# A change to a kernel

A Trainium2 kernel in Tile. Each change is traced through the code before it is run; then its result is given, and at the end why.

## The reference

~~~python
import numpy as np
import jax
import jax.numpy as jnp
def _softmax(x, axis=-1):
    return jax.nn.softmax(x, axis=axis)
def _gelu(x):
    return jax.nn.gelu(x, approximate=True)
def _silu(x):
    return jax.nn.silu(x)
def _sigmoid(x):
    return jax.nn.sigmoid(x)
def _layernorm(x, axis=-1, eps=1e-05):
    m = jnp.mean(x, axis=axis, keepdims=True)
    v = jnp.var(x, axis=axis, keepdims=True)
    return (x - m) / jnp.sqrt(v + eps)
def _scatter_add(tgt, idx, src, axis=0):
    return tgt.at[idx].add(src)
def _segment_sum(src, seg, n):
    return jax.ops.segment_sum(src, seg, n)
kernel_name = 'mk_cond_resid_d2_seqx_r2_fb6e60'
def setup_inputs(seed: int=0):
    np.random.seed(seed)
    _w = jnp.asarray
    def _rec_inputs():
        import jax
        import jax.numpy as jnp
        _rk = jax.random.key(seed)
        x = -0.000125 + 0.9999 * jax.random.normal(jax.random.fold_in(_rk, 1), (8, 512, 512), jnp.float32)
        _lenS = 512 - jax.random.randint(jax.random.fold_in(_rk, 7), (8,), 0, max(1, 512 // 4) + 1, jnp.int32)
        _lenS2 = 512 - jax.random.randint(jax.random.fold_in(_rk, 8), (8,), 0, max(1, 512 // 4) + 1, jnp.int32)
        cond_1024 = -0.00493535 + 1.00056 * jax.random.normal(jax.random.fold_in(_rk, 11), (8, 512), jnp.float32)
        return (x, cond_1024)
    x, cond_1024 = _rec_inputs()
    def _L0_cond_setup():
        import jax, jax.numpy as jnp
        import numpy as np
        N, T, D, H = (64, 256, 512, 512)
        def lstm_scan(x, h0, Wx, Wh, b):
            xW = jnp.einsum('ntd,dg->ntg', x, Wx) + b
            Hdim = h0.shape[1]
            c0 = jnp.zeros_like(h0)
            def step(carry, xw_t):
                prev_h, prev_c = carry
                a = xw_t + prev_h @ Wh
                i = jax.nn.sigmoid(a[:, :Hdim])
                f = jax.nn.sigmoid(a[:, Hdim:2 * Hdim])
                o = jax.nn.sigmoid(a[:, 2 * Hdim:3 * Hdim])
                g = jnp.tanh(a[:, 3 * Hdim:])
                next_c = f * prev_c + i * g
                next_h = o * jnp.tanh(next_c)
                return ((next_h, next_c), next_h)
            _, hs = jax.lax.scan(step, (h0, c0), jnp.swapaxes(xW, 0, 1))
            return jnp.swapaxes(hs, 0, 1)
        key = jax.random.key(seed)
        k1, k2, k3, k4 = jax.random.split(key, 4)
        x = jax.random.normal(k1, (N, T, D), dtype=jnp.float32)
        h0 = jax.random.normal(k2, (N, H), dtype=jnp.float32)
        Wx = jax.random.normal(k3, (D, 4 * H), dtype=jnp.float32) / np.sqrt(D)
        Wh = jax.random.normal(k4, (H, 4 * H), dtype=jnp.float32) / np.sqrt(H)
        b = jnp.zeros((4 * H,), dtype=jnp.float32)
        return {'x': x, 'h0': h0, 'Wx': Wx, 'Wh': Wh, 'b': b}
    _L0_cond_all = _L0_cond_setup()
    _L0_cond_in = {k: v for k, v in _L0_cond_all.items() if k in ('Wx', 'Wh', 'b')}
    del _L0_cond_all
    def _L1_cond_setup():
        import jax, jax.numpy as jnp
        import numpy as np
        key = jax.random.key(seed)
        ks = jax.random.split(key, 8)
        B, L, D, N, K = (4, 2048, 512, 64, 4)
        return {'x': jax.random.normal(ks[0], (B, L, D), dtype=jnp.float32), 'conv_w': jax.random.normal(ks[1], (K, 1, D), dtype=jnp.float32) * 0.1, 'conv_b': jnp.zeros((D,), dtype=jnp.float32), 'Wp': jax.random.normal(ks[2], (D, 2 * N), dtype=jnp.float32) * (1.0 / np.sqrt(D)), 'bp': jnp.zeros((2 * N,), dtype=jnp.float32), 'Ws': jax.random.normal(ks[3], (D, N), dtype=jnp.float32) * (1.0 / np.sqrt(D)), 'bs': jnp.zeros((N,), dtype=jnp.float32), 'A_log': jax.random.normal(ks[4], (N,), dtype=jnp.float32) * 0.02, 'dt_log': jax.random.normal(ks[5], (N,), dtype=jnp.float32) * 0.02, 'Wo': jax.random.normal(ks[6], (N, D), dtype=jnp.float32) * (1.0 / np.sqrt(N)), 'bo': jnp.zeros((D,), dtype=jnp.float32)}
    _L1_cond_all = _L1_cond_setup()
    _L1_cond_in = {k: v for k, v in _L1_cond_all.items() if k in ('conv_b', 'Wp', 'bp', 'Ws', 'bs', 'A_log', 'dt_log', 'Wo', 'bo')}
    del _L1_cond_all
    return {'x': x, 'cond_1024': cond_1024, 'L0_cond_Wx': _L0_cond_in['Wx'], 'L0_cond_Wh': _L0_cond_in['Wh'], 'L0_cond_b': _L0_cond_in['b'], 'L1_cond_conv_b': _L1_cond_in['conv_b'], 'L1_cond_Wp': _L1_cond_in['Wp'], 'L1_cond_bp': _L1_cond_in['bp'], 'L1_cond_Ws': _L1_cond_in['Ws'], 'L1_cond_bs': _L1_cond_in['bs'], 'L1_cond_A_log': _L1_cond_in['A_log'], 'L1_cond_dt_log': _L1_cond_in['dt_log'], 'L1_cond_Wo': _L1_cond_in['Wo'], 'L1_cond_bo': _L1_cond_in['bo']}
def reference(x, cond_1024, L0_cond_Wx, L0_cond_Wh, L0_cond_b, L1_cond_conv_b, L1_cond_Wp, L1_cond_bp, L1_cond_Ws, L1_cond_bs, L1_cond_A_log, L1_cond_dt_log, L1_cond_Wo, L1_cond_bo):
    import jax
    import jax.numpy as jnp
    def _L0_cond_ref(x, h0, Wx, Wh, b):
        import jax, jax.numpy as jnp
        import numpy as np
        N, T, D, H = (64, 256, 512, 512)
        def lstm_scan(x, h0, Wx, Wh, b):
            xW = jnp.einsum('ntd,dg->ntg', x, Wx) + b
            Hdim = h0.shape[1]
            c0 = jnp.zeros_like(h0)
            def step(carry, xw_t):
                prev_h, prev_c = carry
                a = xw_t + prev_h @ Wh
                i = jax.nn.sigmoid(a[:, :Hdim])
                f = jax.nn.sigmoid(a[:, Hdim:2 * Hdim])
                o = jax.nn.sigmoid(a[:, 2 * Hdim:3 * Hdim])
                g = jnp.tanh(a[:, 3 * Hdim:])
                next_c = f * prev_c + i * g
                next_h = o * jnp.tanh(next_c)
                return ((next_h, next_c), next_h)
            _, hs = jax.lax.scan(step, (h0, c0), jnp.swapaxes(xW, 0, 1))
            return jnp.swapaxes(hs, 0, 1)
        return lstm_scan(x, h0, Wx, Wh, b)
    def _L1_cond_ref(x, conv_w, conv_b, Wp, bp, Ws, bs, A_log, dt_log, Wo, bo):
        import jax, jax.numpy as jnp
        import numpy as np
        B, L, D = x.shape
        K = conv_w.shape[0]
        N = Ws.shape[1]
        x_pad = jnp.pad(x, ((0, 0), (K - 1, 0), (0, 0)))
        conv = conv_b + sum((x_pad[:, k:k + L, :] * conv_w[k, 0] for k in range(K)))
        proj = conv @ Wp + bp
        B_t = jax.nn.softplus(proj[..., :N])
        C_t = jnp.tanh(proj[..., N:])
        u = x @ Ws + bs
        A = -jax.nn.softplus(A_log)
        dt = jax.nn.softplus(dt_log)
        decay = 1.0 + dt * A
        def step(state, inputs):
            u_t, b_t, c_t = inputs
            state = decay * state + dt * b_t * u_t
            return (state, c_t * state)
        init = jnp.zeros((B, N), dtype=x.dtype)
        xs = tuple((jnp.swapaxes(a, 0, 1) for a in (u, B_t, C_t)))
        _, ys = jax.lax.scan(step, init, xs, unroll=4)
        y = jnp.swapaxes(ys, 0, 1)
        return y @ Wo + bo
    x = x + _L0_cond_ref(x, cond_1024, L0_cond_Wx, L0_cond_Wh, L0_cond_b)
    x = x + _L1_cond_ref(x, cond_1024[:, None, :], L1_cond_conv_b, L1_cond_Wp, L1_cond_bp, L1_cond_Ws, L1_cond_bs, L1_cond_A_log, L1_cond_dt_log, L1_cond_Wo, L1_cond_bo)
    return x
_drawn_inputs = setup_inputs
def setup_inputs(seed=0):
    import zlib
    import numpy as np
    out = dict(_drawn_inputs(seed))
    spreads = {'L0_cond_b': (0.0, 0.1),
     'L1_cond_conv_b': (0.0, 0.1),
     'L1_cond_bp': (0.0, 0.1),
     'L1_cond_bs': (0.0, 0.1),
     'L1_cond_bo': (0.0, 0.1)}
    factors = {'L1_cond_A_log': 6.591, 'L1_cond_dt_log': 4.592}
    for name, (base, spread) in spreads.items():
        noise = np.random.default_rng([zlib.crc32(name.encode()), seed]).standard_normal(out[name].shape)
        drawn = base * np.exp(spread * noise) if base else spread * noise
        out[name] = jnp.asarray(drawn.astype(out[name].dtype))
    for name, factor in factors.items():
        out[name] = (out[name] * factor).astype(out[name].dtype)
    return out
~~~

## The kernel

This version passes the check below. Lines that stand in the diff are not repeated here, as marked.

~~~python
from contextlib import ExitStack
import concourse.bass as bass
import concourse.tile as tile
from concourse import mybir
from concourse.masks import make_identity
from concourse._compat import with_exitstack
F16 = mybir.dt.float16
F32 = mybir.dt.float32
I32 = mybir.dt.int32
AF = mybir.ActivationFunctionType
ALU = mybir.AluOpType
AX = mybir.AxisListType
PSUM = bass.MemoryType.PSUM
# ... lines 14 to 37 stand in the diff
        self.free = {i: -10 for i in range(len(banks))}
    def add(self, eng, fn, deps=(), after=-1, gap=1, take=None, give=None, cost=1):
        k = self.n
        self.n += 1
        self.q[eng].append((k, fn, tuple(d for d in deps if d is not None), after, gap, take, give, cost))
        return k
    def _try(self, eng, step):
        q = self.q[eng]
        if not q:
            return 0
        k, fn, deps, after, gap, take, give, cost = q[0]
        if step is not None and step <= after:
            return 0
        for d in deps:
            if d not in self.done or (step is not None and self.done[d] + gap > step):
                return 0
        if take is not None:
            ok = [i for i, f in self.free.items() if step is None or f < step]
            if not ok:
                return 0
            i = min(ok, key=lambda i: self.free[i])
            take["i"], take["b"] = i, self.banks[i]
            del self.free[i]
        q.pop(0)
        fn()
        self.done[k] = -10 if step is None else step
        if give is not None:
            self.free[give["i"]] = self.done[k]
# ... lines 66 to 79 stand in the diff
    NBLK = T // BLK
    l1blocks = [(i * BLK, BLK, 0) for i in range(NBLK - 1)] + [(T - 32, 16, 4), (T - 16, 8, 4), (T - 8, 8, 2)]
    v, s, pe, sp = nc.vector, nc.scalar, nc.tensor, nc.sync
    cp = ctx.enter_context(tc.tile_pool(name="cp", bufs=1))
# ... lines 84 to 95 stand in the diff
        t = cp.tile(list(src.shape), F32, name=name)
        q.dma_start(t, src)
        return t
    def load_x(n, t0=0, t1=BLK):
# ... lines 100 to 141 stand in the diff
            v.memset(gate[h][i], 0.0)
    hln2 = cp.tile([128, 1], F32, name="hln2")
    v.memset(hln2, LN2 / 2)
    half = cp.tile([128, 1], F32, name="half")
    v.memset(half, 0.5)
    def softplus_act(a, e, x):
        s.activation(e, a, AF.Exp, scale=-1.0)
        s.activation(a, a, AF.Tanh, scale=0.5, bias=hln2[0:64])
        s.activation(x, a, AF.Square, scale=-0.5, bias=half[0:64])
    def softplus_dve(a, e, x, r, p):
        return [lambda: v.tensor_scalar(p, x, SC4[4], SC4[3], op0=ALU.mult, op1=ALU.add),
                lambda: v.scalar_tensor_tensor(e, a, 1.0, e, op0=ALU.add, op1=ALU.mult),
                lambda: v.tensor_tensor(p, p, x, op=ALU.mult),
                lambda: v.scalar_tensor_tensor(p, p, SC4[2], x, op0=ALU.add, op1=ALU.mult),
                lambda: v.scalar_tensor_tensor(p, p, SC4[1], x, op0=ALU.add, op1=ALU.mult),
                lambda: v.scalar_tensor_tensor(p, p, SC4[0], e, op0=ALU.add, op1=ALU.mult),
                lambda: v.tensor_tensor(r, r, p, op=ALU.add)]
    dect = {}
    for L in sorted(set(L for _, L, _ in l1blocks)):
        dect[L] = cp.tile([64, NB, L], F32, name=f"dect{L}")
# ... lines 162 to 169 stand in the diff
    dt = sp2[3][:, 1:2]
    dec = cp.tile([64, 1], F32, name="dec")
    decay = [lambda: v.tensor_scalar(sp2[3], al2, 0.0, None, op0=ALU.max), *softplus_dve(*sp2),
             lambda: v.tensor_tensor(dec, sp2[3][:, 0:1], dt, op=ALU.mult),
# ... lines 174 to 284 stand in the diff
        last = fl.add("pl", lambda k=k: pe.matmul(bk0["b"][:, 0:1], wp[:, k], cb[:, k:k + 1], start=k == 0, stop=k == 3),
                      take=bk0 if k == 0 else None)
    fl.add("al", lambda: s.activation(bpc, bk0["b"][:, 0:1], AF.Identity, bias=bp), deps=(last,), gap=0, give=bk0)
# ... lines 288 to 306 stand in the diff
        N = L * NB
        A = t0 + L - 1
        X, Xp = x2b[i % 3], x2b[(i + 2) % 3]
        H0 = 7 * NB
        Lp = l1blocks[i - 1][1] if i else 0
        p1 = hist[-1] if i else {}
        p2 = hist[-2] if i > 1 else {}
        me = {}
# ... lines 315 to 321 stand in the diff
            halo = fl.add("al", lambda: s.activation(X[:, :, 0:H0], Xp[:, :, Lp * NB:Lp * NB + H0], AF.Copy),
                          deps=(p1["x2"], free), after=A)
        x2 = []
# ... lines 325 to 331 stand in the diff
        cvd = {}
        for j in range(8):
            for k in range(pk, 4):
                def f(k=k, j=j):
                    src = X[:, k, j * NB:j * NB + N]
                    if j:
                        v.scalar_tensor_tensor(cv[:, k, 0:N], src, cond[:, k, j:j + 1], cv[:, k, 0:N],
                                               op0=ALU.mult, op1=ALU.add)
                    elif pk:
                        s.activation(cv[:, k, 0:N], src, AF.Copy, scale=cond[:, k, 0:1])
                    else:
                        s.activation(cv[:, k, 0:N], src, AF.Identity, bias=cb[:, k:k + 1], scale=cond[:, k, 0:1])
                deps = (halo, x2[k], p1.get("proj")) if j == 0 else (cvd[k],) if j == 1 else ()
                cvd[k] = fl.add("dve" if j else "al", f, after=A, deps=deps, cost=cost)
        bk = {}
        for k in range(4):
            def f(k=k, bk=bk):
                pe.matmul(bk["b"][0:64, 0:N], ws[:, k], X[:, k, H0:H0 + N], start=k == 0, stop=k == 3)
            last = fl.add("pl", f, deps=(x2[k], p2.get("u")), after=A, take=bk if k == 0 else None, cost=unit)
        fl.add("al", lambda bk=bk: s.activation(u[:, 0:N], bk["b"][0:64, 0:N], AF.Identity, bias=bs),
               deps=(last,), gap=0, give=bk)
        bk = {}
        mms = [(wpj[:, j, k], X[:, k, j * NB:j * NB + N], (halo, x2[k])) for k in range(pk) for j in range(8)]
        mms += [(wp[:, k], cv[:, k, 0:N], (cvd[k],)) for k in range(pk, 4)]
        for m, (w_, r_, deps) in enumerate(mms):
            def f(m=m, w_=w_, r_=r_, bk=bk):
                pe.matmul(bk["b"][:, 0:N], w_, r_, start=m == 0, stop=m == len(mms) - 1)
            last = fl.add("pl", f, deps=deps, after=A, take=None if m else bk, cost=unit)
        me["proj"] = last
        b = bpc if pk else bp
        def act1(bk=bk):
            s.activation(ab[:, 0:N], bk["b"][0:64, 0:N], AF.Abs, bias=b[0:64])
            s.activation(rl[:, 0:N], bk["b"][0:64, 0:N], AF.Relu, bias=b[0:64])
        def act2(bk=bk):
            softplus_act(ab[:, 0:N], e[:, 0:N], x[:, 0:N])
            s.activation(C[:, 0:N], bk["b"][64:128, 0:N], AF.Tanh, bias=b[64:128])
        last = fl.add("al2", act1, deps=(last, p2.get("wo")), gap=0)
        last = fl.add("al2", act2, deps=(last, p1.get("y")), give=bk)
        for f in softplus_dve(ab[:, 0:N], e[:, 0:N], x[:, 0:N], rl[:, 0:N], w[:, 0:N]):
            fl.add("d2", f, deps=(last,), cost=cost)
        def tb(a):
            return a[:, 0:N].rearrange("p (t b) -> p t b", b=NB)
        def bt(a):
            return a[:, 0:N].rearrange("p (b t) -> p t b", b=NB)
        me["u"] = fl.add("d2", lambda: v.scalar_tensor_tensor(bt(e), tb(rl), dt, tb(u), op0=ALU.mult, op1=ALU.mult),
                         cost=cost)
        fl.add("d2", lambda: v.scalar_tensor_tensor(bt(e)[:, 0], carry, dec, bt(e)[:, 0],
                                                    op0=ALU.mult, op1=ALU.add), cost=0.3)
        fl.add("d2", lambda: v.tensor_tensor_scan(w[:, 0:N], dect[L].rearrange("p b t -> p (b t)"), e[:, 0:N], 0.0,
                                                  op0=ALU.mult, op1=ALU.add), cost=cost)
        fl.add("d2", lambda: v.tensor_copy(carry, bt(w)[:, L - 1]), cost=0.2)
        me["y"] = y = fl.add("d2", lambda: v.tensor_tensor(tb(C), tb(C), bt(w), op=ALU.mult), cost=cost)
        kb = min(2 * NT // N, 4)
        for k0 in range(0, 4, kb):
            bk = {}
            for k in range(k0, k0 + kb):
                def f(k=k, bk=bk):
                    pe.matmul(bk["b"][:, k % kb * N:k % kb * N + N], wo[:, k], C[:, 0:N], start=True, stop=True)
                me["wo"] = last = fl.add("pl2", f, deps=(y,), take=None if k % kb else bk, cost=unit)
            for k in range(k0, k0 + kb):
                def g(k=k, bk=bk):
                    v.scalar_tensor_tensor(o[:, k, 0:N], bk["b"][:, k % kb * N:k % kb * N + N], bo[:, k:k + 1],
                                           X[:, k, H0:H0 + N], op0=ALU.add, op1=ALU.add)
# ... lines 395 to 425 stand in the diff
            v.transpose(self.Z[:, 6:8].rearrange("p g r -> p (g r)"), self.P[:, 192:256])
        def a(self):
            o = self.o
            v.tensor_tensor(self.zp[:, 0:48].rearrange("p (g b) -> p g b", b=8),
                            self.Z[:, 0:6, o:o + 8], self.Z[:, 0:6, o + 8:o + 16], op=ALU.add)
        def b(self):
            o = self.o
# ... lines 433 to 453 stand in the diff
            v.tensor_tensor(self.hf, r8(self.G1), r8(self.tc), op=ALU.mult)
        def l(self):
# ... lines 456 to 509 stand in the diff
    dummy(TAILD)
    while nl1 < len(l1blocks):
        add_l1(nl1, *l1blocks[nl1])
        nl1 += 1
    fl.drain(("al2", "d2", "d2", "d2", "pl", "pl", "dve", "al"))
    fl.drain()
    assert not any(fl.q.values())
    ms.__exit__(None, None, None)
def layout(x, cond, Wx, Wh, b, cb, Wp, bp, Ws, bs, Al, dl, Wo, bo):
    import numpy as np
# ... lines 520 to 539 stand in the diff
    import numpy as np
    return np.ascontiguousarray(o.reshape(4, 32, 4, T, 8).transpose(4, 3, 0, 2, 1).reshape(8, T, 512))
def kernel(x, cond_1024, L0_cond_Wx, L0_cond_Wh, L0_cond_b, L1_cond_conv_b, L1_cond_Wp, L1_cond_bp,
           L1_cond_Ws, L1_cond_bs, L1_cond_A_log, L1_cond_dt_log, L1_cond_Wo, L1_cond_bo):
    import numpy as _np
    import concourse.bacc as _bacc
    import concourse.tile as _tile
    from concourse import mybir as _mybir
    from concourse.bass_utils import run_bass_kernel_spmd as _run
    ins = layout(*(_np.asarray(a) for a in (
        x, cond_1024, L0_cond_Wx, L0_cond_Wh, L0_cond_b, L1_cond_conv_b, L1_cond_Wp, L1_cond_bp,
        L1_cond_Ws, L1_cond_bs, L1_cond_A_log, L1_cond_dt_log, L1_cond_Wo, L1_cond_bo)))
    T = x.shape[1]
    nc = _bacc.Bacc("TRN2", target_bir_lowering=False, num_devices=1)
    arrays, args = {}, []
    for name, a in ins.items():
        arrays[f"in_{name}_dram"] = a
        args.append(nc.dram_tensor(f"in_{name}_dram", a.shape, _mybir.dt.from_np(a.dtype), kind="ExternalInput").ap())
    args.append(nc.dram_tensor("out_0_dram", (128, 4, T, 8), F32, kind="ExternalOutput").ap())
    with _tile.TileContext(nc) as tc:
        lstm_conv_ssm_kernel(tc, *args)
    r = _run(nc, [arrays], core_ids=[0])
    return unlayout(r.results[0]["out_0_dram"], T)
~~~

## The check

Each version is built for the chip and then run in the instruction-level simulator with its race detector on. The run must end, and the outputs must be finite and agree with the reference within bounds. A version can fail by a data race, a semaphore race, a deadlock, NaN or inf, wrong values, a read of memory that it has not written, or a refusal by the build. The simulator fills memory that was never written with NaN and refuses most reads of bytes that still belong to an earlier tile. Tile gives a tile its slot at its first write; tiles of one tag take their slots in the order in which the code first writes them, while other ready work may be reordered; a deadlock over slots is found when the kernel is built.

## Change 1, to the kernel above

~~~diff
--- before.py
+++ after.py
@@ -14,24 +14,17 @@
 NB = 8
 BLK = 32
 NT = BLK * NB
-XB = 16
-NX = XB * NB
-ZS = 128.0
 EXP1 = float(1 << 23)
-ORDER = (
-    "f TA tA aA P bA gA oA vA cA jA kA TB iA mA aB tB gB pA lA bB vB cB oB kB E jB mB iB lB pB f P f",
-    "TA tA aA gA bA TB vA aB cA oA gB tB jA kA bB vB iA oB mA pA cB lA jB kB E mB iB pB lB f")
-PE_ORDER = (((0, 0), (0, 1), (0, 2), (0, 3), (1, 0), (1, 1), (1, 2), (1, 3)),
-            ((1, 0), (1, 1), (0, 0), (0, 1), (0, 2), (0, 3), (1, 2), (1, 3)))
-PE_ROOM = (4, 8)
-LAST = 3
-DUMMY = (6, 12)
+FMAX = 65504.0
+ORDER = "TA tA aA gA bA TB vA oA aB gB cA jA tB kA bB oB vB pA mA iA jB cB lA kB pB iB mB lB f f E"
+PE_ORDER = ((0, 0), (0, 1), (1, 0), (0, 2), (0, 3), (1, 1), (1, 2), (1, 3))
+DUMMY = 8
 TAILD = 14
 LN2 = 0.6931471805599453
 SC4 = (0.50000000196943715, 0.16666578983769903, 0.10006213430882915, 0.06990354708447671, 0.07043664317052891)
 class Filler:
     def __init__(self, banks):
-        self.q = {q: [] for q in ("pe", "act", "pl2", "d2", "al2", "pl", "dve", "al", "sp")}
+        self.q = {q: [] for q in ("po", "xa", "xd", "pl2", "d2", "al2", "pl", "dve", "al", "sp")}
         self.done = {}
         self.n = 0
         self.banks = banks
@@ -66,14 +59,14 @@
         return cost
     def pop(self, eng, step):
         return self._try(eng, step)
-    def drain(self, engs=("pe", "act", "al2", "d2", "d2", "d2", "pl2", "pl2", "pl", "pl", "dve", "al", "sp"),
+    def drain(self, engs=("po", "xa", "xd", "al2", "d2", "d2", "d2", "pl2", "pl2", "pl", "pl", "dve", "al", "sp"),
               upto=None):
         def more(e):
             return self.q[e] and (upto is None or self.q[e][0][0] <= upto)
         while any([more(e) and self._try(e, None) for e in engs]):
             pass
 @with_exitstack
-def lstm_conv_ssm_kernel(ctx: ExitStack, tc: tile.TileContext, xT, condT, wx, wh, bgp, cbp, wpp, bpp,
+def lstm_conv_ssm_kernel(ctx: ExitStack, tc: tile.TileContext, xT, condT, wx, wh, brow, cbp, wpp, bpp,
                          wsp, bsp, alogp, dtlogp, wop, bop, outT):
     nc = tc.nc
     T = xT.shape[2]
@@ -84,12 +77,18 @@
     st = ctx.enter_context(tc.tile_pool(name="st", bufs=2))
     pp = ctx.enter_context(tc.tile_pool(name="pp", bufs=1, space=PSUM))
     xbuf = [cp.tile([128, 4, NT], F32, name=f"x{i}") for i in range(4)]
-    wx_sb = cp.tile([128, 4, 16, 128], F32, name="wx_sb")
-    whh = cp.tile([128, 4, 4, 512], F16, name="whh")
-    whl = cp.tile([128, 4, 4, 512], F16, name="whl")
-    xw2 = cp.tile([128, 2, XB // 2, 16, 32], F32, name="xw2")
-    xw = [cp.tile([128, XB // 2, 16, 32], F32, name="xw0"), xw2[:, 0], xw2[:, 1]]
-    wraw = xw2.rearrange("p a m g r -> p (a m g r)").rearrange("p (k q c) -> p k q c", k=4, q=4)
+    wb = [[cp.tile([128, 4, 4, 512], F16, name=f"w{m}{p}") for p in "hl"] for m in "hx"]
+    wraw = cp.tile([128, 8, 2048], F32, name="wraw")
+    def carve(slot, off, shape, parts=128):
+        n = 1
+        for d in shape:
+            n *= d
+        a = wraw[0:parts, slot, off:off + n]
+        if len(shape) == 2:
+            a = a.rearrange("p (a b) -> p a b", a=shape[0])
+        elif len(shape) == 3:
+            a = a.rearrange("p (a b c) -> p a b c", a=shape[0], b=shape[1])
+        return a
     ms = tc.manual_schedule()
     ms.__enter__()
     def const(src, name, q=sp):
@@ -100,42 +99,47 @@
         if n < NBLK:
             sp.dma_start(xbuf[n % 4][:, :, t0 * NB:t1 * NB],
                          xT[:, :, n * BLK + t0:n * BLK + t1, :].rearrange("p k t b -> p k (t b)"))
-    cond, bg = const(condT, "cond", s), const(bgp, "bg", s)
-    al2 = cp.tile([64, 2], F32, name="al2")
-    s.dma_start(al2[:, 0:1], alogp)
-    s.dma_start(al2[:, 1:2], dtlogp)
-    whc = [(k, 0, 4) for k in range(3)] + [(3, 0, 2), (3, 2, 4)]
-    for k, q0, q1 in whc:
-        sp.dma_start(wraw[:, k, q0:q1], wh[:, k, q0:q1])
-    load_x(0, 0, XB)
-    for g in range(0, 16, 4):
-        sp.dma_start(wx_sb[:, :, g:g + 4], wx[:, :, g:g + 4])
-    load_x(0, XB, BLK)
+    seq = [(m, k) for k in range(4) for m in range(2)]
+    for c, (m, k) in enumerate(seq):
+        for q in range(2):
+            sp.dma_start(wraw[:, c, 1024 * q:1024 * q + 1024],
+                         (wh, wx)[m][:, k, 2 * q:2 * q + 2].rearrange("p q c -> p (q c)"))
+        if c == 0:
+            cond = const(condT, "cond", s)
+            braw = cp.tile([64, 512], F32, name="braw")
+            nc.gpsimd.memset(braw, 0.0)
+            s.dma_start(braw[0:4], brow)
+            s.dma_start(braw[32:36], brow)
+            al2 = cp.tile([64, 2], F32, name="al2")
+            s.dma_start(al2[:, 0:1], alogp)
+            s.dma_start(al2[:, 1:2], dtlogp)
+        if c == 1:
+            load_x(0, 0, 16)
+    load_x(0, 16, BLK)
     load_x(1)
     cb, wp, bp = const(cbp, "cb"), const(wpp, "wp"), const(bpp, "bp")
     ws, bs, wo, bo = const(wsp, "ws"), const(bsp, "bs"), const(wop, "wo"), const(bop, "bo")
     hb = [cp.tile([128, 4, BLK, NB], F32, name=f"hb{i}") for i in range(2)]
     stat = [cp.tile([128, 4, 32], F16, name=f"stat{i}") for i in range(2)]
-    gate = [[cp.tile([128, 96], F32, name=f"gate{h}{i}") for i in range(2)] for h in range(2)]
+    xs = [cp.tile([128, 4, BLK // 2, 32], F16, name=f"xs{i}") for i in range(2)]
+    xc = cp.tile([128, 4, NT], F32, name="xc")
+    gate = [[cp.tile([128, 128], F32, name=f"gate{h}{i}") for i in range(2)] for h in range(2)]
     x2b = [cp.tile([128, 4, 7 * NB + NT], F32, name=f"x2b{i}") for i in range(3)]
     hpb = [[pp.tile([128, 512], F32, name=f"hp{h}{i}") for i in range(2)] for h in range(2)]
     hp = [[t[:, 0:256] for t in r] for r in hpb]
-    zp = [pp.tile([128, 96], F32, name=f"zp{i}") for i in range(2)]
+    zp = [pp.tile([128, 64], F32, name=f"zp{i}") for i in range(2)]
     fps = [pp.tile([128, 2 * NT], F32, name=f"fps{i}") for i in range(2)]
-    lps = fps[0]
     ident = cp.tile([128, 128], F32, name="ident")
     make_identity(nc, ident)
-    for t in (xw[0], *x2b):
+    bmov = cp.tile([128, 512], F16, name="bmov")
+    nc.gpsimd.memset(bmov, 0.0)
+    bst = cp.tile([128, 4, 32], F16, name="bst")
+    v.memset(bst, 0.0)
+    for j in range(2):
+        v.scalar_tensor_tensor(bst[:, :, 16 * j:16 * j + 8], ident[:, 0:4].unsqueeze(2).to_broadcast([128, 4, 8]), 2048.0,
+                               ident[:, 32:36].unsqueeze(2).to_broadcast([128, 4, 8]), op0=ALU.mult, op1=ALU.add)
+    for t in x2b:
         nc.gpsimd.memset(t, 0.0)
-    ones = cp.tile([1, 128], F32, name="ones")
-    v.memset(ones, 1.0)
-    floor = cp.tile([1, 2], F32, name="floor")
-    v.memset(floor[:, 0:1], 128.0)
-    v.memset(floor[:, 1:2], float(2.0 ** -20))
-    zst = cp.tile([128, 128], F16, name="zst")
-    zmov = cp.tile([128, 256], F16, name="zmov")
-    v.memset(zst, 0.0)
-    v.memset(zmov, 0.0)
     for i in range(2):
         v.memset(stat[i], 0.0)
         for h in range(2):
@@ -162,8 +166,6 @@
         v.memset(dect[L], 0.0)
     carry = cp.tile([64, NB], F32, name="carry")
     v.memset(carry, 0.0)
-    shm = cp.tile([128, 16], F32, name="shm")
-    v.memset(shm, 0.0)
     sp2 = [cp.tile([64, 2], F32, name=f"sp2{i}") for i in range(5)]
     s.activation(sp2[0], al2, AF.Abs)
     softplus_act(*sp2[0:3])
@@ -174,111 +176,130 @@
              lambda: v.tensor_scalar(dec, dec, -1.0, 1.0, op0=ALU.mult, op1=ALU.add)]
     for d in dect.values():
         decay.append(lambda d=d: v.tensor_scalar(d[:, :, 1:], d[:, :, 1:], dec, None, op0=ALU.add))
-    mw = cp.tile([128, 5], F32, name="mw")
-    mc = cp.tile([128, 4], F32, name="mc")
-    m2 = cp.tile([128, 2], F32, name="m2")
-    for i, (k, q0, q1) in enumerate(whc):
-        v.tensor_reduce(mw[:, i:i + 1], wraw[:, k, q0:q1].rearrange("p q c -> p (q c)"), AX.X, ALU.max,
-                        apply_absolute_value=True)
-        if i == 0:
-            for n in range(4):
-                v.tensor_reduce(mc[:, n:n + 1], cond[:, n], AX.X, ALU.max, apply_absolute_value=True)
-            v.tensor_reduce(m2[:, 1:2], mc, AX.X, ALU.max)
-    v.tensor_reduce(m2[:, 0:1], mw, AX.X, ALU.max)
+    s2 = cp.tile([128, 8, 2], F32, name="s2")
+    sq = cp.tile([128, 8], F32, name="sq")
+    SW = cp.tile([128, 8, 2], F32, name="sw")
+    SX = cp.tile([128, 8], F32, name="sx")
+    RH = cp.tile([128, 4], F32, name="rh")
+    shm = cp.tile([128, 4, 8], F32, name="shm")
+    junk = cp.tile([128, 1024], F16, name="junk")
+    wpart = lambda w, g: w.rearrange("p (q h c) -> p q h c", h=2, c=256)[:, :, :, 64 * (g == 0):64 + 192 * (g == 0)]
+    CLS = (0, 1)
+    def norm(c):
+        for q in range(2):
+            s.activation(junk, wraw[:, c, 1024 * q:1024 * q + 1024], AF.Square, accum_out=s2[:, c, q:q + 1])
+    def scales(c):
+        m, k = seq[c]
+        i = slice(c, c + 1)
+        v.tensor_tensor(sq[:, i], s2[:, c, 0:1], s2[:, c, 1:2], op=ALU.add)
+        v.tensor_single_scalar(sq.bitcast(I32)[:, i], sq.bitcast(I32)[:, i], 0x7F000000, op=ALU.bitwise_and)
+        for j in range(2):
+            v.tensor_scalar(SW.bitcast(I32)[:, c, j:j + 1], sq.bitcast(I32)[:, i], -0.5, (196 - j) * EXP1,
+                            op0=ALU.mult, op1=ALU.add)
+        v.tensor_scalar(SX.bitcast(I32)[:, i], SW.bitcast(I32)[:, c, 0:1], -1.0, 254 * EXP1, op0=ALU.mult, op1=ALU.add)
+        if m == 0:
+            v.tensor_scalar(SX[:, i], SX[:, i], 32768.0, None, op0=ALU.min)
+            v.tensor_scalar(shm[:, k], SX[:, i].to_broadcast([128, 8]), 0.5, None, op0=ALU.mult)
+            v.tensor_scalar(RH.bitcast(I32)[:, k:k + 1], SX.bitcast(I32)[:, i], -1.0, 254 * EXP1,
+                            op0=ALU.mult, op1=ALU.add)
+    def hi(eng, c, g, q=slice(0, 4)):
+        m, k = seq[c]
+        dst = wpart(wb[m][0][:, k].rearrange("p q c -> p (q c)"), g)[:, q]
+        src = wpart(wraw[:, c], g)[:, q]
+        sc = SW[:, c, 1 - g:2 - g]
+        if eng is s:
+            s.activation(dst, src, AF.Copy, scale=sc)
+        else:
+            eng.tensor_scalar(dst, src, sc, None, op0=ALU.mult)
+    def lo(c, g):
+        m, k = seq[c]
+        for h in range(2):
+            w = [wpart(wb[m][p][:, k].rearrange("p q c -> p (q c)"), g)[:, :, h] for p in range(2)]
+            v.scalar_tensor_tensor(w[1], wpart(wraw[:, c], g)[:, :, h], SW[:, c, 1 - g:2 - g], w[0],
+                                   op0=ALU.mult, op1=ALU.subtract)
+    def split(eng, c, src, dst, tmp):
+        eng.tensor_scalar(tmp, src, SX[:, c:c + 1], None, op0=ALU.mult)
+        eng.tensor_scalar(tmp, tmp, FMAX, -FMAX, op0=ALU.min, op1=ALU.max)
+        eng.tensor_copy(dst[0], tmp)
+        eng.tensor_tensor(dst[1], tmp, dst[0], op=ALU.subtract)
+    def x_parts(n, k, t0=0, t1=BLK):
+        pr = lambda a: a[:, k, t0 * NB:t1 * NB].rearrange("p (m j b) -> p m j b", j=2, b=NB)
+        st_ = xs[n % 2][:, k, t0 // 2:t1 // 2].rearrange("p m (j r) -> p m j r", j=2)
+        return pr(xbuf[n % 4]), pr(xc), (st_[:, :, :, 0:8], st_[:, :, :, 8:16])
+    def stationary(eng, c):
+        m, k = seq[c]
+        if m:
+            src, tmp, dst = x_parts(0, k, 0, 12)
+        else:
+            src, tmp, dst = cond[:, k], xc[:, k, 248:256], (stat[0][:, k, 0:8], stat[0][:, k, 8:16])
+        split(eng, c, src, dst, tmp)
     def warm(n, w):
         for _ in range(n):
-            pe.matmul(hpb[1][1][:, 0:256], ident, w, start=True, stop=True)
-    warm(5, wraw[:, 2, 0, 0:256])
-    for i in range(2):
-        pe.transpose(lps[0:1, 128 * i:128 * i + 128], m2[:, i:i + 1], ident)
-    warm(2, wraw[:, 3, 0, 0:256])
-    eb = cp.tile([1, 2], F32, name="eb")
-    v.tensor_reduce(eb, lps[0:1, 0:256].rearrange("p (i f) -> p i f", i=2), AX.X, ALU.max)
-    v.tensor_tensor(eb, eb, floor, op=ALU.max)
-    v.tensor_single_scalar(eb.bitcast(I32), eb.bitcast(I32), 0x7F800000, op=ALU.bitwise_and)
-    pe.matmul(lps[:, 0:2], ones, eb, start=True, stop=True)
-    scl = cp.tile([128, 9], F32, name="scl")
-    si = scl.bitcast(I32)
-    SW, SC, SWH, SH, S1, S1H, R0, INV0, RH = (scl[:, i:i + 1] for i in range(9))
-    v.tensor_scalar(si[:, 0:2], lps.bitcast(I32)[:, 0:2], -1.0, 267 * EXP1, op0=ALU.mult, op1=ALU.add)
-    v.tensor_scalar(SWH, SW, 0.5, None, op0=ALU.mult)
-    v.tensor_scalar(si[:, 3:4], si[:, 0:1], -1.0, 260 * EXP1, op0=ALU.mult, op1=ALU.add)
-    v.tensor_scalar(SH, SH, float(2.0 ** 13), None, op0=ALU.min)
-    v.tensor_scalar(shm, shm, SH, None, op0=ALU.add)
-    v.tensor_tensor(S1H, SW, SH, op=ALU.mult)
-    bgs = cp.tile([128, 16], F32, name="bgs")
-    v.tensor_scalar(bgs, bg, S1H, None, op0=ALU.mult)
-    v.tensor_scalar(S1, S1H, 2.0, None, op0=ALU.mult)
+            pe.matmul(fps[1][:, 0:256], w[0][:, 0:128], w[1], start=True, stop=True)
+    def bias_mm(P, h):
+        for q in range(4):
+            pe.matmul(hp[h][P % 2][32 * q:32 * q + 32, :], bst[:, q], bmov[:, 256 * h:256 * h + 256],
+                      start=True, stop=False, tile_position=(0, 32 * q), skip_group_check=True)
+    def x_mm(P, h, ks):
+        S = xs[P // (BLK // 2) % 2]
+        for k in ks:
+            for W in wb[1]:
+                for q in range(4):
+                    pe.matmul(hp[h][P % 2][32 * q:32 * q + 32, :], S[:, k, P % (BLK // 2)],
+                              W[:, k, q, 256 * h:256 * h + 256],
+                              start=False, stop=False, tile_position=(0, 32 * q), skip_group_check=True)
+    def h_mm(t, h, ks):
+        S = stat[t % 2]
+        o = 16 * (t % 2)
+        for k in ks:
+            for wi, W in enumerate(wb[0]):
+                for q in range(4):
+                    pe.matmul(hp[h][(t // 2) % 2][32 * q:32 * q + o + 16, :], S[:, k, 0:o + 16],
+                              W[:, k, q, 256 * h:256 * h + 256],
+                              start=False, stop=(k == 3 and wi == 1),
+                              tile_position=(0, 32 * q), skip_group_check=True)
+    b2 = cp.tile([64, 512], F32, name="b2")
+    for g, f in ((0, 0.5), (1, 1.0)):
+        w = [a.rearrange("p (h c) -> p h c", c=256)[:, :, 64 * (g == 0):64 + 192 * (g == 0)] for a in (b2, braw)]
+        nc.gpsimd.tensor_scalar(w[0], w[1], f, None, op0=ALU.mult)
+    nc.gpsimd.tensor_scalar(bmov[0:64], b2, 1.0 / 2048, None, op0=ALU.mult)
+    v.scalar_tensor_tensor(bmov[32:64], bmov[32:64], -2048.0, b2[32:64], op0=ALU.mult, op1=ALU.add)
     for h in range(2):
-        v.tensor_scalar(bgs[:, 8 * h + 4:8 * h + 6], bg[:, 8 * h + 4:8 * h + 6], S1, None, op0=ALU.mult)
-    def xw_bank(gb):
-        return hpb[gb // 8][gb // 4 % 2][:, gb % 4 * NX:gb % 4 * NX + NX]
-    def xw_out(m, gb, src):
-        dst = xw[m % 3].rearrange("p m g (j r) -> p m g j r", j=2)[:, :, gb, :, 0:NB]
-        src = src.rearrange("p (m j b) -> p m j b", j=2, b=NB)
-        s.activation(dst, src, AF.Identity, bias=bgs[:, gb:gb + 1], scale=S1 if gb % 8 in (4, 5) else S1H)
-    def pairT(t, h):
-        v.transpose(hp[h][(t // 2) % 2], xw[t // XB % 3][:, t % XB // 2, 8 * h:8 * h + 8, :]
-                    .rearrange("p g r -> p (g r)"))
-    wcols = ((0, 128, SWH), (128, 192, SW), (192, 256, SWH))
-    wpart = lambda w, h, c: w.rearrange("p k q c -> p (k q) c")[:, :, 256 * h + c[0]:256 * h + c[1]]
-    x00 = xw[0][:, 0, :, 0:NB]
-    def split_hi(h, n):
-        c = wcols[n]
-        s.activation(wpart(whh, h, c), wpart(wraw, h, c), AF.Copy, scale=c[2])
-    def split_lo(h, n):
-        c = wcols[n]
-        v.scalar_tensor_tensor(wpart(whl, h, c), wpart(wraw, h, c), c[2], wpart(whh, h, c),
-                               op0=ALU.mult, op1=ALU.subtract)
-    def xw_mm(b):
-        for gb in range(4 * b, 4 * b + 4):
-            for kc in range(4):
-                pe.matmul(xw_bank(gb), wx_sb[:, kc, gb], xbuf[0][:, kc, 0:NX], start=kc == 0, stop=kc == 3)
-    def xw_ev(b):
-        for gb in range(4 * b, 4 * b + 4):
-            xw_out(0, gb, xw_bank(gb))
-    def seed(h):
-        zero(h)
-        v.tensor_scalar(x00[:, 8 * h:8 * h + 8], x00[:, 8 * h:8 * h + 8], R0, None, op0=ALU.mult)
-        pairT(0, h)
-    def zero(h):
-        for i in range(2):
-            pe.matmul(hp[h][i], zst, zmov, start=True, stop=True)
-    for n in range(3):
-        split_hi(0, n)
-    v.tensor_scalar(stat[0][:, :, 0:8], cond, SC, None, op0=ALU.mult)
-    v.scalar_tensor_tensor(stat[0][:, :, 8:16], cond, SC, stat[0][:, :, 0:8], op0=ALU.mult, op1=ALU.subtract)
-    v.tensor_scalar(si[:, 8:9], si[:, 3:4], -1.0, 253 * EXP1, op0=ALU.mult, op1=ALU.add)
-    v.tensor_tensor(R0, SC, RH, op=ALU.mult)
-    v.tensor_tensor(INV0, SC, SW, op=ALU.mult)
-    v.tensor_scalar(si[:, 7:8], si[:, 7:8], -1.0, 254 * EXP1, op0=ALU.mult, op1=ALU.add)
-    for n in range(3):
-        split_lo(0, n)
-    c = wcols[0]
-    v.tensor_scalar(wpart(whh, 1, c), wpart(wraw, 1, c), c[2], None, op0=ALU.mult)
-    xw_mm(0)
-    xw_ev(0)
-    for n in (1, 2):
-        split_hi(1, n)
-    xw_mm(1)
-    xw_ev(1)
-    for n in range(3):
-        split_lo(1, n)
-    xw_mm(2)
-    xw_ev(2)
-    seed(0)
-    xw_mm(3)
-    xw_ev(3)
-    for i in range(2):
-        nc.gpsimd.memset(xw2[:, i], 0.0)
-    cv = cp.tile([128, 4, NT], F32, name="l1cv")
-    e, w, x = (cp.tile([64, NT], F32, name="l1" + nm) for nm in "ewx")
-    lt = [[cp.tile([64, NT], F32, name=f"l1{nm}{i}") for nm in ("u", "ab", "rl", "C")]
-          + [cp.tile([128, 4, NT], F32, name=f"l1o{i}")] for i in range(2)]
+        bias_mm(0, h)
+    for c, (m, k) in enumerate(seq):
+        norm(c)
+        warm(DUMMY, (wraw[:, c].bitcast(F16)[:, 0:256],) * 2)
+        scales(c)
+        if c:
+            for g in CLS:
+                lo(c - 1, g)
+        if c < 7:
+            if m:
+                hi(nc.gpsimd, c, 0)
+                hi(nc.gpsimd, c, 1)
+            else:
+                hi(s, c, 0)
+                hi(nc.gpsimd, c, 1)
+            stationary(nc.gpsimd, c)
+        else:
+            hi(nc.gpsimd, c, 1)
+            hi(s, c, 0, slice(0, 2))
+            hi(v, c, 0, slice(2, 4))
+            stationary(v, c)
+            for g in CLS:
+                lo(c, g)
+    for k in range(4):
+        for h in range(2):
+            h_mm(0, h, (k,))
+        for h in range(2):
+            x_mm(0, h, (k,))
+    cv = carve(0, 0, (4, NT))
+    e, w, x = (carve(0, 1024 + 256 * i, (NT,), 64) for i in range(3))
+    lt = [[carve(1, 1024 * i + 256 * j, (NT,), 64) for j in range(4)] + [carve(2, 1024 * i, (4, NT))] for i in range(2)]
     fl = Filler(fps)
     for f in decay:
         fl.add("dve", f)
-    wpj = cp.tile([128, 8, 4, 128], F32, name="wpj")
+    wpj = wraw[:, 3:5].rearrange("p s c -> p (s c)").rearrange("p (j k c) -> p j k c", j=8, k=4)
     bpc = cp.tile([128, 1], F32, name="bpc")
     bk0 = {}
     for k in range(4):
@@ -288,19 +309,18 @@
     for k in range(4):
         for j in range(8):
             fl.add("al", lambda k=k, j=j: s.activation(wpj[:, j, k], wp[:, k], AF.Copy, scale=cond[:, k, j:j + 1]))
-    def add_xw(m, after):
-        n, c0 = m * XB // BLK, m * XB % BLK * NB
-        for gb in range(16):
-            bk = {}
-            for kc in range(4):
-                def mm(gb=gb, kc=kc, bk=bk):
-                    pe.matmul(bk["b"][:, 0:NX], wx_sb[:, kc, gb], xbuf[n % 4][:, kc, c0:c0 + NX],
-                              start=kc == 0, stop=kc == 3)
-                last = fl.add("pe", mm, after=after, take=bk if kc == 0 else None)
-            def ev(gb=gb, bk=bk):
-                xw_out(m, gb, bk["b"][:, 0:NX])
-            xwlast[m] = fl.add("act", ev, deps=(last,), after=after, gap=0, give=bk)
-    xwlast = {}
+    xlast = {}
+    def add_x(n, t0=0, after=-1):
+        for k in range(4):
+            src, tmp, dst = x_parts(n, k, t0)
+            c = 2 * k + 1
+            def f(src=src, tmp=tmp, c=c):
+                nc.gpsimd.tensor_scalar(tmp, src, SX[:, c:c + 1], None, op0=ALU.mult)
+                nc.gpsimd.tensor_scalar(tmp, tmp, FMAX, -FMAX, op0=ALU.min, op1=ALU.max)
+            a = fl.add("po", f, deps=(xlast.get((n - 1, k)),), after=after)
+            a = fl.add("xa", lambda tmp=tmp, dst=dst: s.activation(dst[0], tmp, AF.Copy), deps=(a,), after=after)
+            xlast[n, k] = fl.add("xd", lambda tmp=tmp, dst=dst: v.tensor_tensor(dst[1], tmp, dst[0], op=ALU.subtract),
+                                 deps=(a,), after=after)
     hist = []
     def add_l1(i, t0, L, pk):
         n, r0 = divmod(t0, BLK)
@@ -315,7 +335,7 @@
         hist.append(me)
         u, ab, rl, C, o = lt[i % 2]
         unit, cost = max(N / 128, 1), N / 300 + 0.15
-        kk = max(k for k in (1, 2, 4) if k * N <= NT)
+        kk = 1
         free = hist[-4].get("out") if i > 2 else None
         halo = None
         if i:
@@ -325,7 +345,7 @@
         for k in range(0, 4, kk):
             def f(k=k):
                 v.scalar_tensor_tensor(X[:, k:k + kk, H0:H0 + N],
-                                       hb[n % 2][:, k:k + kk, r0:r0 + L, :].rearrange("p k t b -> p k (t b)"), RH,
+                                       hb[n % 2][:, k:k + kk, r0:r0 + L, :].rearrange("p k t b -> p k (t b)"), RH[:, k:k + 1],
                                        xbuf[n % 4][:, k:k + kk, r0 * NB:r0 * NB + N], op0=ALU.mult, op1=ALU.add)
             x2 += [fl.add("dve", f, deps=(free,), after=A, cost=kk * cost)] * kk
         me["x2"] = x2[-1]
@@ -395,31 +415,21 @@
                 me["out"] = fl.add("d2", g, deps=(last,), gap=0, give=bk if k == k0 + kb - 1 else None, cost=cost)
         fl.add("sp", lambda: sp.dma_start(outT[:, :, t0:t0 + L, :].rearrange("p k t b -> p k (t b)"), o[:, :, 0:N]),
                deps=(me["out"],))
-    add_xw(1, -1)
-    def h_mm(t, h, ks):
-        S = stat[t % 2]
-        o = 16 * (t % 2)
-        for k in ks:
-            for wi, W in enumerate((whh, whl)):
-                for q in range(4):
-                    pe.matmul(hp[h][(t // 2) % 2][32 * q:32 * q + o + 16, :], S[:, k, 0:o + 16],
-                              W[:, k, q, 256 * h:256 * h + 256],
-                              start=False, stop=(k == 3 and wi == 1),
-                              tile_position=(0, 32 * q), skip_group_check=True)
+    add_x(0, 12)
     class Chain:
         def __init__(self, t, half):
             h = half
-            self.inv = INV0 if t == 0 else 1.0 / ZS
             self.o = 16 * (t % 2)
             self.S = stat[(t + 1) % 2][:, 2 * h:2 * h + 2, 16 - self.o:32 - self.o]
             self.G, self.Gn = gate[h][t % 2], gate[h][(t + 1) % 2]
             self.P, self.zp = hp[h][(t // 2) % 2], zp[h]
             self.hf = hb[(t // BLK) % 2][:, 2 * h:2 * h + 2, t % BLK, :]
+            self.shm = shm[:, 2 * h:2 * h + 2].rearrange("p k b -> p (k b)")
             self.Z = st.tile([128, 8, 32], F32, tag=f"Z{h}", name=f"Z{t}_{h}")
             self.zo = st.tile([128, 16], F32, tag=f"zo{h}", name=f"zo{t}_{h}")
             self.u = st.tile([128, 2, 16], F32, tag=f"u{h}", name=f"u{t}_{h}")
             self.G1 = st.tile([128, 16], F32, tag=f"G1{h}", name=f"G1{t}_{h}")
-            self.tc = zp[h][:, 80:96]
+            self.tc = st.tile([128, 16], F32, tag=f"tc{h}", name=f"tc{t}_{h}")
         def T(self):
             v.transpose(self.Z[:, 0:6].rearrange("p g r -> p (g r)"), self.P[:, 0:192])
         def t(self):
@@ -433,21 +443,20 @@
             v.tensor_tensor(self.zo.rearrange("p (g b) -> p g b", b=8),
                             self.Z[:, 6:8, o:o + 8], self.Z[:, 6:8, o + 8:o + 16], op=ALU.add)
         def g(self):
-            s.activation(self.G[:, 0:48], self.zp[:, 0:48], AF.Tanh, scale=self.inv)
+            s.activation(self.G[:, 0:48], self.zp[:, 0:48], AF.Tanh)
         def o_(self):
-            s.activation(self.G[:, 48:64], self.zo, AF.Tanh, scale=self.inv)
+            s.activation(self.G[:, 48:64], self.zo, AF.Tanh)
         def v(self):
-            v.scalar_tensor_tensor(self.u, self.G[:, 0:32].rearrange("p (a s) -> p a s", a=2), 1.0,
-                                   self.G[:, 32:96].rearrange("p (a s) -> p a s", a=2)[:, :, 0:16],
-                                   op0=ALU.add, op1=ALU.mult)
+            v.scalar_tensor_tensor(self.u, self.G[:, 16:48].rearrange("p (a s) -> p a s", a=2), 1.0,
+                                   self.G.rearrange("p (a s) -> p a s", a=2)[:, :, 0:16], op0=ALU.add, op1=ALU.mult)
         def c(self):
-            v.scalar_tensor_tensor(self.zp[:, 64:80], self.u[:, 1], 0.5, self.u[:, 0], op0=ALU.mult, op1=ALU.add)
+            v.scalar_tensor_tensor(self.zp[:, 48:64], self.u[:, 1], 0.5, self.u[:, 0], op0=ALU.mult, op1=ALU.add)
         def k(self):
-            s.activation(self.tc, self.zp[:, 64:80], AF.Tanh, scale=0.5)
+            s.activation(self.tc, self.zp[:, 48:64], AF.Tanh, scale=0.5)
         def p(self):
-            s.activation(self.Gn[:, 64:80], self.zp[:, 64:80], AF.Copy)
+            s.activation(self.Gn[:, 64:80], self.zp[:, 48:64], AF.Copy)
         def j(self):
-            v.scalar_tensor_tensor(self.G1, self.G[:, 48:64], 1.0, shm, op0=ALU.add, op1=ALU.mult)
+            v.scalar_tensor_tensor(self.G1, self.G[:, 48:64], 1.0, self.shm, op0=ALU.add, op1=ALU.mult)
         def i(self):
             v.tensor_tensor(self.S[:, :, 0:8], r8(self.G1), r8(self.tc), op=ALU.mult)
         def m(self):
@@ -456,54 +465,45 @@
             v.tensor_tensor(self.S[:, :, 8:16], self.hf, self.S[:, :, 0:8], op=ALU.subtract)
     def dummy(n):
         for _ in range(n):
-            pe.matmul(fps[min(fl.free)][:, 0:256], whl[:, 0, 0, 0:128], whh[:, 0, 0, 0:256], start=True, stop=True)
+            pe.matmul(fps[min(fl.free)][:, 0:256], wb[0][1][:, 0, 0, 0:128], wb[0][0][:, 0, 0, 0:256], start=True, stop=True)
     def r8(a):
         return a.rearrange("p (k b) -> p k b", b=8)
     nl1 = 0
     for t in range(T):
         n, r = divmod(t, BLK)
-        if t % XB == XB - 2:
-            nxt = t // XB + 1
-            fl.drain(("pe", "act"), upto=xwlast.get(nxt, -1))
-            assert nxt not in xwlast or xwlast[nxt] in fl.done
-        if t % XB == 0 and t + 2 * XB < T:
-            add_xw(t // XB + 2, t - 1)
         if r == 0:
             assert all(h["x2"] in fl.done for h, (b0, *_) in zip(hist, l1blocks) if b0 < t - BLK)
             load_x(n + 2)
+            if n + 1 < NBLK:
+                add_x(n + 1, 0, t)
         if nl1 < len(l1blocks) and l1blocks[nl1][0] + l1blocks[nl1][1] <= t:
             add_l1(nl1, *l1blocks[nl1])
             nl1 += 1
-        for h, k in PE_ORDER[t % 2]:
-            if (t, h, k) == (0, 1, 0):
-                seed(1)
-            h_mm(t, h, (k,))
-        room = PE_ROOM[t % 2] + LAST * (t >= T - XB)
-        for _ in range(4):
-            room -= fl.pop("pe", t)
-        while room >= 1:
+        if t:
+            for h, k in PE_ORDER:
+                h_mm(t, h, (k,))
+        P = t // 2 + 1
+        if 2 * P < T:
+            assert P < 6 or all( xlast[2 * P // BLK, k] in fl.done for k in range(4))
+            bias_mm(P, t % 2)
+            x_mm(P, t % 2, range(4))
+        room = 1 if 2 * P < T else 4
+        while room > 0:
             cost = fl.pop("pl2", t) or fl.pop("pl", t)
             room -= cost
             if not cost:
                 break
-        if room > PE_ROOM[t % 2] - 4 and fl.free:
-            dummy(DUMMY[t % 2])
+        fl.pop("po", t)
         ch = {"A": Chain(t, 0), "B": Chain(t, 1)}
-        np = 0
-        for op in ORDER[t % 2].split():
+        for op in ORDER.split():
             if op == "f":
                 left = 1
                 while left > 0.3:
-                    got = fl.pop("d2", t) or fl.pop("dve", t)
+                    got = fl.pop("xd", t) or fl.pop("d2", t) or fl.pop("dve", t)
                     left -= got or 1
             elif op == "E":
-                fl.pop("act", t)
                 for _ in range(2):
-                    fl.pop("al2", t) or fl.pop("al", t)
-            elif op == "P":
-                if t + 2 < T:
-                    pairT(t + 2, np)
-                np += 1
+                    fl.pop("xa", t) or fl.pop("al2", t) or fl.pop("al", t)
             else:
                 getattr(ch[op[1]], "o_" if op[0] == "o" else op[0])()
         fl.pop("sp", t)
@@ -520,20 +520,20 @@
     def rows(w):
         w = w.reshape(4, 4, 32, -1)
         return np.ascontiguousarray(w.transpose(0, 2, 1, 3).reshape(128, 4, -1))
-    order = [0, 0, 1, 1, 3, 3, 2, 2] * 2
+    order = [3, 3, 0, 0, 1, 1, 2, 2] * 2
     chunk = [0, 1] * 4 + [2, 3] * 4
     T = x.shape[1]
     gx = rows(Wx).reshape(128, 4, 4, 4, 4, 32)
     gh = rows(Wh).reshape(128, 4, 4, 4, 4, 32)
     gb = b.reshape(4, 4, 4, 32)
-    wx = np.stack([gx[:, :, g, :, k, :].reshape(128, 4, 128) for g, k in zip(order, chunk)], 2)
+    wx = np.stack([gx[:, :, g, :, k, :] for g, k in zip(order, chunk)], 3).reshape(128, 4, 4, 512)
     wh = np.stack([gh[:, :, g, :, k, :] for g, k in zip(order, chunk)], 3).reshape(128, 4, 4, 512)
-    bb = np.stack([gb[g, :, k, :].reshape(128) for g, k in zip(order, chunk)], 1)
+    bb = np.stack([gb[g, :, k, :] for g, k in zip(order, chunk)], 1).reshape(4, 512)
     xT = rows(x.transpose(2, 1, 0).reshape(512, T * 8)).reshape(128, 4, T, 8)
     cT = rows(cond.T)
     wo = Wo.reshape(64, 4, 4, 32).transpose(0, 2, 1, 3).reshape(64, 4, 128)
     c1 = lambda a: np.ascontiguousarray(a.reshape(-1, 1))
-    d = dict(xT=xT, condT=cT, wx=wx, wh=wh, bg=bb, cb=rows(cb)[:, :, 0], wp=rows(Wp), bp=c1(bp),
+    d = dict(xT=xT, condT=cT, wx=wx, wh=wh, brow=bb, cb=rows(cb)[:, :, 0], wp=rows(Wp), bp=c1(bp),
              ws=rows(Ws), bs=c1(bs), alog=c1(Al), dtlog=c1(dl), wo=wo, bo=rows(bo)[:, :, 0])
     return {k: np.ascontiguousarray(a) for k, a in d.items()}
 def unlayout(o, T):
~~~

### Trace

1. Inventory, in diff order.
 - Constants: `XB`, `ZS` and the order tables go; `FMAX`, a single `ORDER` and `DUMMY = 8` come. Queues are `po`, `xa`, `xd`.
 - Tiles: `wb` (4 × 16 KiB), `wraw` [128,8,2048] F32 (64 KiB), `carve` views; `wx_sb`, `xw` go.
 - - Loads: 16 half-chunk loads, `braw`, `al2`, x, constants.
 - New `xs`, `xc`, `bmov`, `bst`; `gate` is 128 wide; `zp` is [128,64].
 - Scales become per partition and per chunk (`s2`, `sq`, `SW`, `SX`, `RH`, `shm`).
 - `warm` writes `fps[1]` from an F16 bitcast of `wraw`. `bias_mm`, `x_mm` and `h_mm` write `hp`.
 - L1 scratch and `wpj` live in `wraw`; `add_x` replaces `add_xw`; `kk = 1`.
 - Chain columns, main loop and `layout` are reordered.

2. Space. Removed: 32+16+16+32+16 KiB, plus separate L1 scratch of about 23 KiB and `wpj` at 16 KiB. Added: 64+64+8+4 KiB and about 7 KiB of small tiles. The total does not grow. PSUM: four `hpb`, two `zp`, two `fps` tiles make 8 banks.

3. Scale arithmetic. A row of 2048 weights with variance 1/512 has a square sum near 4, exponent field 129. Masking with `0x7F000000` leaves 128. Then -64 + 196 = 132 gives `SW` = 32, with 16 for j=1. `SX` has field 254-132 = 122, so 1/32. All these integers are multiples of 2^23 and exact in fp32. `SX*SW` = 1, so dropping `self.inv` is consistent. `RH` = 1/`SX` restores h for L1. Values of w·32 and x/32 fit in fp16 with a useful low part.

4. Column order. `order` = 3,3,0,0,1,1,2,2 puts the tanh gate in columns 0:64 and i, f, o in 64:256. `wpart(...,0)` takes 64:256 with `SW[:, c, 1:2]`, the half scale; g=1 takes 0:64 with the full scale. `b2` uses 0.5 and 1.0 over the same windows. All agree.

5. Chain. `G[:,0:16]` is g, 16:48 is i and f, 48:64 is o, 64:80 is twice c. `v` pairs `G[:,16:48]` with columns 0:16 and 64:80 of the 128-wide tile. `c` gives u0 + u1/2, which is 2c. In `ORDER`, `bA` precedes `oA`, `oA` precedes `jA`, `kA` precedes `mA iA`, and `lA` follows both; B has the same order. No stale read appears.

6. Does the bias have defined rows? `braw` is zeroed, then rows 0:4 and 32:36 are loaded. `bst` row q holds 2048, row 32+q holds 1, in columns 0:8 and 16:24. `bmov[0:64]` is b/2048 in fp16, and rows 32:64 become b2 - 2048·fp16(b/2048). The sum is b. Rows 64:128 are zero by memset.

7. PSUM accumulation. `bias_mm` uses `start=True` on rows 32q:32q+32. The Trainium skill (PSUM) states that this clears the bank over the written quadrants only, so the four q groups do not clear each other. `x_mm` and `h_mm` then add with `start=False`. At t=0, P=1 and h=0 write `hp[0][1]`; at t=1, h=1 writes `hp[1][1]`. At t=2, P=2 rewrites `hp[0][0]`, last read in step 1. P=0 is started before the chunk loop. An early `stop` at k==3 followed by more adds has no effect on hardware, and `skip_group_check=True` is set.

8. Are `xs` columns present in time? The prologue splits times 0 to 11, so P 0 to 5. P=6 is issued at t=10. `add_x(0,12)` has four `po` items, popped at t=0..3; `xa` follows one step later, `xd` another, so k=3 is done near t=5. Block 1 is queued at t=0 for P=16, which is t=30. At t=32 block 2 starts into `xs[0]`, last read for P=15 at t=29. Last pair P=255 belongs to block 15, queued at t=480-32. The assert holds.

9. Filler throughput. A full block needs about 28+4 `dve`, 14.5 `d2` and 4 `xd` units, near 51, against 64 slots per 32 steps. PE needs 12 pops per 32, and `room = 1` permits one per step. The `x2` assert has margin.

10. Carved views. Slot 0: `cv` 0:1024, e/w/x up to 1792. Slot 1: up to 2048. Slot 2: two `o` of 1024. Slots 3:5 hold 8·4·128 = 4096 for `wpj`. No overlap; all are of one tile, so the old reads in `lo` and `warm` order against the new writes through dependency tracking.

11. Operand legality. GpSimd touches only SBUF tiles (`braw`, `xbuf`, `xc`, `wraw`, `wb`, `xs`, `stat` among them). Patterns carry at most three free dims. VectorE ops with two SBUF inputs start in one quadrant, `bmov[32:64]` with `b2[32:64]` included.

12. What values does `warm` multiply? `warm(DUMMY, (wraw[:, c].bitcast(F16)[:, 0:256],) * 2)` reads the first 128 fp32 weights of each partition as 256 halves. Every other half is the low 16 mantissa bits of a random fp32 normal. An fp16 whose five exponent bits are all ones is inf or NaN. That happens for about one low half in 32. The stationary slice has 128 partitions × 64 low halves = 8192, so about 256 non-finite values; the moving operand has about 512. Each output column sums over 128 partitions, so nearly all of `fps[1][:, 0:256]` becomes NaN. The removed version multiplied `ident` by fp32 `wraw`, which is finite.

13. Does that NaN reach an output? L1 matmuls taking `fps[1]` open with `start=True`, which overwrites, and their readers take only the columns written. `dummy` also starts afresh from finite `wb`. So no output inherits it. Yet the NaN is a computed result written by the first `warm` at c=0, on initialised data, on every run. Whether the simulator objects to it at the instruction is not settled by the printed lines; the check lists NaN or inf as a failure, also on the way.

14. Weighing. Layout, scales, deadlines and aliasing close. The one certain anomaly is the non-finite matmul in `warm`, met before the first time step. Forecast: the run is stopped by NaN or inf in `fps[1]`; if the check looks only at outputs, the version passes, because `start=True` on each later `fps` group closes the access.

Verdict before the run: it produces NaN or inf (chance of passing: 42 in 100).

### Result

The version produced NaN or inf.

~~~text
NonfiniteError: wraw_72 has 485 nan elements, 1.4801025390625%
~~~

## Trying a fix

Step 12 found this fault. The 485 NaN elements of `wraw_72` are 1.4801025390625% of 32768, the 128 × 256 halves of the F16 view in `warm`, near its one low half in 32. Reading the same tile as F32 cures it and keeps the pacing by chunk.

~~~diff
--- before.py
+++ after.py
@@ -269,5 +269,5 @@
     for c, (m, k) in enumerate(seq):
         norm(c)
-        warm(DUMMY, (wraw[:, c].bitcast(F16)[:, 0:256],) * 2)
+        warm(DUMMY, (wraw[:, c, 0:256],) * 2)
         scales(c)
         if c:
~~~

Both operands are now finite F32 weights from the first loaded half of chunk `c`, so the operands and `fps[1]` stay finite. Shapes remain 128 columns against 256, and no space is added; the removed code also ran F32 warm matmuls. The risk is a second fault that the first stop hid, in the chunk scales, the `x_mm` deadlines or the carved views, all of which the trace found sound. Chance of passing: 82 in 100.

The patched version passed the check.

The pass confirms that finite F32 operands remove the stop, and that the check found no second fault behind it; it was not run on a chip. The patch cures the fault: the same tile is read, at its true type. It gives up the F16 warm-up operands of the change. The high halves of the F16 view, or the finite `bst` and `bmov`, would also do, though the constants would lose the pacing by chunk.

## Why change 1 failed

The deciding rule is that a non-finite operand fails even if its product is discarded; it comes from the message, which names the tile read and not `fps[1]`. Before the change, `warm` multiplied `ident` by fp32 `wraw` slices, and both were finite. On a chip the warm result in `fps[1]` is dropped: later groups open with `start=True`, which by the Trainium skill (PSUM) overwrites, and their readers take only written columns. Only the checker is shown to object; the change was not run on a chip.

The trace in hindsight. The forecast of NaN was right, and step 12 decided it. Step 12 errs in "nearly all of `fps[1][:, 0:256]` becomes NaN": high halves are finite, so rows and columns both made of high halves stay finite, and about three quarters become NaN. Step 14 errs in "stopped by NaN or inf in `fps[1]`": the message names `wraw_72`, the operand. Step 13 left open whether the simulator objects at the instruction; the message settles that it does, and on what is read. The patched version passed, which agrees with the space, scale, deadline and alias counts of the other steps.

To carry over. When a matmul, even a warm-up one, is changed to read a tile through a bitcast to another float type, work out which bit patterns the view gives: the low 16 mantissa bits of fp32 data read as fp16 are non-finite about once in 32, and this simulator rejects the operand even though the product is discarded.
